# A change to a kernel

A Trainium2 kernel in raw Bass. Each change is traced through the code before it is run; then its result is given, and at the end why.

## The inputs

The reference program's inputs, by name, type and shape:

~~~text
x: float32 [32, 128, 512]
ctx_512: float32 [32, 128, 128]
g_xattn: float32 [1]
g_ffn: float32 [1]
L0_ffn_Wg1: float32 [8, 512]
L0_ffn_Wg2: float32 [8, 8]
L0_ffn_Wup: float32 [8, 256, 512]
L0_ffn_bup: float32 [8, 256]
L0_ffn_Wdown: float32 [8, 512, 256]
L0_ffn_bdown: float32 [8, 512]
~~~

## The kernel

This version passes the check below. Parts that the changes do not touch are left out, as marked.

~~~python
import concourse.bass as bass
from concourse import mybir
from contextlib import ExitStack
F32 = mybir.dt.float32
F32R = mybir.dt.float32r
BF16 = mybir.dt.bfloat16
I32 = mybir.dt.int32
U32 = mybir.dt.uint32
ALU = mybir.AluOpType
ACT = mybir.ActivationFunctionType
X_AXIS = mybir.AxisListType.X
P = 128
B, S, D = 32, 128, 512
KV, G, HD = 8, 4, 16
H = KV * G
E, HE = 8, 256
DC, HC = D // P, HE // P
# ... lines 18 to 27 left out
PAIR = 2 * E
PAD = 64
REGION = B * S + P
ROWS = E * REGION
TILES = 2 * B + E - 1
# ... lines 33 to 39 stand in the diff
EPS = 1e-5
TAB0 = 24
SPIN_FIRST = 10
SPIN_NEXT = 4
UP = 12582912.0
# ... lines 45 to 52 stand in the diff
def valid(b, n=B):
    return not isinstance(b, int) or 0 <= b < n
def wait(eng, sem, value):
    if not isinstance(value, int) or value > 0:
        eng.wait_ge(sem, value)
# ... lines 58 to 72 left out
    return out
MIX = mix_steps()
TSTEPS = MIX[-1] + 8
def mixed_at(s):
    return [m for m in range(B) if MIX[m] == s]
# ... lines 78 to 84 stand in the diff
            return stack.enter_context(nc.sbuf_tensor(name, shape, dt))
        def sem(name):
            return top.enter_context(nc.semaphore(name))
        slot_all = sb("slot_all", [P, 2 * B], F32)
        gap_all = sb("gap_all", [P, B], F32)
# ... lines 90 to 101 left out
        z_s = [sb(f"z_s{i}", [P, D], F32, p12) for i in range(RING)]
# ... lines 103 to 106 left out
        tab_e = sb("tab_e", [P, TILES], I32, p12)
        tab_r = sb("tab_r", [P, TILES], I32, p12)
        egap = sb("egap", [P, B], F32, p12)
        coef = [sb(f"coef{i}", [P, B], F32, p12) for i in range(2)]
# ... lines 111 to 113 left out
        x_in = [sb(f"x_in{i}", [P, D], F32, p1) for i in range(2)]
        c_in = [sb(f"c_in{i}", [P, P], F32, p1) for i in range(2)]
        q_perm = sb("q_perm", [P, D], F32, p1)
        q_t = [sb(f"q_t{i}", [P, D], F32, p1) for i in range(RING)]
        k_t = [sb(f"k_t{i}", [P, 2 * P], F32, p1) for i in range(RING)]
        v_aug = [sb(f"v_aug{i}", [P, KV * 32], F32, p1) for i in range(RING)]
        probs = sb("probs", [P, KV * G * S], F32, p1)
        o_sb = sb("o_sb", [P, G * S], F32, p1)
        nm_parts = sb("nm_parts", [P, D], BF16, p1)
        nm_t = [sb(f"nm_t{i}", [P, D], BF16, p1) for i in range(2)]
        nmax = [sb(f"nmax{i}", [P, H], F32, p1) for i in range(2)]
        z_t = sb("z_t", [P, D], F32, p1)
# ... lines 126 to 129 left out
        before = sb("before", [P, P], BF16, p1)
        ones_b = sb("ones_b", [P, P], BF16, p1)
        spin = sb("spin", [P, D], BF16, p1)
# ... lines 133 to 146 left out
        th_sb = sb("th_sb", [E, S], F32, p1)
# ... lines 148 to 157 left out
        x_res = [sb(f"x_res{i}", [P, D], F32, p1) for i in range(2)]
        slot_i = [sb(f"slot_i{i}", [P, 2], I32, p1) for i in range(RING)]
        z = [sb(f"z{i}", [P, D], F32, p1) for i in range(RING)]
# ... lines 161 to 166 left out
        p2 = ExitStack()
        bup = sb("bup", [P, E * HE], F32, p2)
        zh = [sb(f"zh{i}", [P, D], F32R, p2) for i in range(2)]
        zl = [sb(f"zl{i}", [P, D], F32R, p2) for i in range(2)]
        u_sb = [sb(f"u_sb{i}", [P, HE], F32, p2) for i in range(2)]
        t_sb = [sb(f"t_sb{i}", [P, HE], F32, p2) for i in range(2)]
        hh = [sb(f"hh{i}", [P, HE], F32R, p2) for i in range(2)]
# ... lines 174 to 180 stand in the diff
        back = sb("back", [P, LEVELS * PAIR], F32, pt)
        back_by = sb("back_by", [P, LEVELS * PAIR], F32, pt)
        shift = sb("shift", [P, 2 * B], F32, pt)
# ... lines 184 to 192 stand in the diff
        st_ps = top.enter_context(nc.psum_tensor("st_ps", [P, 2 * HALF], F32))
        bank_q, bank_a, bank_b, bank_c = (top.enter_context(nc.psum_tensor(f"bank_{n}", [P, 512], F32)) for n in "qabc")
        bank = [s_ps[:, 0:512], s_ps[:, 512:1024], st_ps[:, 0:512], st_ps[:, 512:1024],
                bank_q[:, :], bank_a[:, :], bank_b[:, :], bank_c[:, :]]
        const_ready = sem("const_ready")
        const_dma = sem("const_dma")
        gate_ready, spin_ready = sem("gate_ready"), sem("spin_ready")
        x_loaded = [sem(f"x_loaded{i}") for i in range(2)]
        c_loaded = [sem(f"c_loaded{i}") for i in range(2)]
        res_loaded = [sem(f"res_loaded{i}") for i in range(2)]
        w_loaded = sem("w_loaded")
        w_hi_done, w_lo_done = sem("w_hi_done"), sem("w_lo_done")
        n_stats, n_mv, n_ve, n_rs, n_done = (sem(f"n_{n}") for n in ("stats", "mv", "ve", "rs", "done"))
        v_done, parity_done, pick_done = sem("v_done"), sem("parity_done"), sem("pick_done")
        qt_done, kt_done, qt_copied, kt_copied = sem("qt_done"), sem("kt_done"), sem("qt_copied"), sem("kt_copied")
        s_done, max_done = sem("s_done"), sem("max_done")
        nm_hi, nm_lo, nmt_done, nmt_copied = sem("nm_hi"), sem("nm_lo"), sem("nmt_done"), sem("nmt_copied")
        st_done = [sem(f"st_done{i}") for i in range(2)]
        exp_done = [sem(f"exp_done{i}") for i in range(2)]
        pv_done, o_copied, on_done = sem("pv_done"), sem("o_copied"), sem("on_done")
        rden_done, att_done, res_done = (sem(n) for n in ("rden_done", "att_done", "res_done"))
        res_stored = [sem(f"res_stored{i}") for i in range(2)]
        o_stats, o_mv, o_ve, o_rs, o_shift, z_done = (
            sem(n) for n in ("o_stats", "o_mv", "o_ve", "o_rs", "o_shift", "z_done"))
        zt_done, zt_copied, lg1_done, th_done, lg2_done, lg_copied = (
            sem(n) for n in ("zt_done", "zt_copied", "lg1_done", "th_done", "lg2_done", "lg_copied"))
        top_done, idx_done, idxf_done, masks_done, m12_done, gap_done = (
            sem(n) for n in ("top_done", "idx_done", "idxf_done", "masks_done", "m12_done", "gap_done"))
# ... lines 221 to 228 stand in the diff
        tile_loaded = [sem(f"tile_loaded{i}") for i in range(RING)]
# ... lines 230 to 244 stand in the diff
        def ring4(b, q, per):
            return (b - q) * (per // 4) + per
        def scattered_all(eng):
            for b in range(B - RING, B):
                eng.wait_ge(scattered[b % RING], ring4(b, b % RING, 32))
        @block.sync
        def _(sp):
            def first_tiles():
# ... lines 253 to 255 left out
                for t in range(RING):
                    row = sp.value_load(tab_r[0:1, t:t + 1], min_val=0, max_val=ROWS - P)
                    sp.dma_start(z_s[t][:, :], slots_d[bass.ds(row, P), :]).then_inc(tile_loaded[t], 16)
            def step(s, u):
                if s == SOLO:
                    sp.wait_ge(pv_done, 2 * B)
                    sp.wait_ge(on_done, 2 * B)
                    sp.dma_start(bdn[:, :], bdn_d.to_broadcast([P, E * D])).then_inc(bdn_loaded, 16)
                b, p = s - O_LOAD, (u - O_LOAD) % 2
                if valid(b):
                    wait(sp, n_done, b - 1)
                    sp.dma_start(x_in[p][:, :], x_d[bass.ds(b, 1), :, :].rearrange("a s d -> (a s) d")).then_inc(x_loaded[p], 16)
                    wait(sp, kt_done, b - 1)
                    wait(sp, v_done, b - 1)
                    sp.dma_start(c_in[p][:, :], ctx_d[bass.ds(b, 1), :, :].rearrange("a s d -> (a s) d")).then_inc(c_loaded[p], 16)
                b, p = s - O_OUT, (u - O_OUT) % 2
                if valid(b):
                    wait(sp, z_done, b - 1)
                    wait(sp, res_stored[p], ring2(b - 2, p))
                    sp.dma_start(x_res[p][:, :], x_d[bass.ds(b, 1), :, :].rearrange("a s d -> (a s) d")).then_inc(res_loaded[p], 16)
                b = s - O_LOAD
                if valid(b):
                    wait(sp, w_lo_done, b)
                    sp.dma_start(wst[:, :], w_d[bass.ds(b, 1), :, :].rearrange("a p n -> (a p) n")).then_inc(w_loaded, 16)
# ... lines 280 to 286 stand in the diff
                    sp.wait_ge(kt_done, B)
                    sp.wait_ge(v_done, B)
                    sp.wait_ge(qt_done, B)
# ... lines 290 to 306 stand in the diff
                sp.dma_start(z_s[n % RING][:, :], slots_d[bass.ds(row, P), :]).then_inc(tile_loaded[n % RING], 16)
# ... lines 308 to 317 stand in the diff
                if 4 <= s < EARLY + RING - 3:
                    load_tile(s + 3)
                if s == 6:
                    sp.wait_ge(ends_done, 1)
                    sp.wait_ge(zero_done, 1)
                    _, found = nc.values_load_multi_w_load_instructions(
                        ends[0:1, :], engines=[mybir.EngineType.SP], min_val=0, max_val=ROWS - P,
# ... lines 325 to 346 stand in the diff
            def hold(i, n):
                wait(pool, held[i], n)
                g.tensor_tensor(tock[:, i:i + 1], tick[:, :], tick[:, :], ALU.mult).then_inc(held[i], 1)
            g.memset(spin[:, :], 0.0).then_inc(spin_ready, 1)
# ... lines 351 to 389 left out
            def tiles_up(caps, counts):
                then(g.tensor_scalar(caps, counts, 1.0 / P, 0.5 - 0.5 / P, ALU.mult, ALU.add))
                then(g.tensor_scalar(caps, caps, UP, None, ALU.add))
                then(g.tensor_scalar(caps, caps, -UP, None, ALU.add))
            def count_tiles(lo, hi):
                if lo == 0:
                    then(g.tensor_tensor(cap[:, 0:E], filled[:, SEG[0] * E:(SEG[0] + 1) * E], filled[:, 0:E],
                                         ALU.subtract))
                    then(g.tensor_scalar(cap[:, 0:E], cap[:, 0:E], float(1 - P), None, ALU.add))
# ... lines 399 to 409 left out
            def add_up(t, n, down):
                while n > down:
                    n //= 2
                    then(g.tensor_tensor(t[..., 0:n], t[..., 0:n], t[..., n:2 * n], ALU.add))
# ... lines 414 to 508 left out
            def rows_of(lo, hi):
# ... lines 510 to 520 left out
                then(g.tensor_tensor(c, c, per_level(back_by), ALU.mult))
# ... lines 522 to 525 left out
                g.tensor_copy(rows_all[:, cols], shift[:, cols]).then_inc(rows_done, 1)
            def step(s, u):
                b0, p0_ = s - O_LOAD, (u - O_LOAD) % 2
                b1, b3 = s - O_NORM, s - O_ST
                b5, p5_, q5 = s - O_GATE, (u - O_GATE) % 2, (u - O_GATE) % RING
                b7, q7 = s - O_SLOT, (u - O_SLOT) % RING
                def weight_rest(b):
                    pool.wait_ge(w_hi_done, b + 1)
                    g.tensor_tensor(w_lo[:, bass.ds(b * WCHUNK, WCHUNK)], wst[:, :],
                                    w_hi[:, bass.ds(b * WCHUNK, WCHUNK)].bitcast(F32),
                                    ALU.subtract).then_inc(w_lo_done, 1)
                if valid(b1) and s > O_OUT:
                    pool.wait_ge(nm_lo, min(b3 + 1, B))
                    weight_rest(b1)
                if valid(b5):
                    pool.wait_ge(res_loaded[p5_], ring2(b5, p5_))
                    pool.wait_ge(att_done, 2 * b5 + 2)
                    g.tensor_tensor(x_res[p5_][:, :], x_res[p5_][:, :], z[q5][:, :], ALU.add).then_inc(res_done, 1)
                if valid(b0):
                    pool.wait_ge(n_mv, b0 + 1)
                    wait(pool, n_done, b0 - 1)
                    wait(pool, n_rs, b0)
                    g.tensor_tensor(ve_n[:, :], mv_n[p0_][:, 1:2], eps[:, :], ALU.add).then_inc(n_ve, 1)
# ... lines 549 to 552 left out
                if valid(b5):
# ... lines 554 to 558 left out
                    g.tensor_tensor(ve_o[:, :], mv_o[:, 1:2], eps[:, :], ALU.add).then_inc(o_ve, 1)
                    pool.wait_ge(o_ve, b5 + 1)
                    wait(pool, z_done, b5)
                    g.tensor_tensor(rs_o[:, :], ve_o[:, :], minus_half[:, :], ALU.pow).then_inc(o_rs, 1)
                    pool.wait_ge(o_rs, b5 + 1)
                    g.tensor_scalar(shift_o[:, :], mv_o[:, 0:1], rs_o[:, 0:1], -1.0, ALU.mult,
                                    ALU.mult).then_inc(o_shift, 1)
                if valid(b7):
                    pool.wait_ge(sloti_done, b7 + 1)
                    hold(0, b7)
                    for j in range(2):
                        g.indirect_dma_start(
                            out=slots_d, out_offset=bass.IndirectOffsetOnAxis(ap=slot_i[q7][:, j:j + 1], axis=0),
                            in_=z[q7][:, :], in_offset=None).then_inc(scattered[q7], 16)
# ... lines 573 to 579 stand in the diff
                table(1, n)
            pool.wait_ge(slotall_done, B)
            scattered_all(pool)
            for b in range(B - 2, B):
                pool.wait_ge(res_stored[b % 2], ring2(b, b % 2))
            newest_tiles()
            ways_back()
# ... lines 587 to 600 stand in the diff
                                             ap=rows_all[:, 2 * m + 1 - j:2 * m + 2 - j], axis=0)
# ... lines 602 to 614 stand in the diff
                    if m == 0 or m in SEG:
                        stored_through(tiles_through(level_of(m)))
                    gather(m, level_of(m))
        @block.scalar
        def _(act):
# ... lines 620 to 627 left out
            def gate_tanh(b):
                act.wait_ge(lg1_done, b + 1)
                wait(act, lg2_done, b)
                a.activation(th_sb[:, :], bank_c[0:E, S:2 * S], ACT.Tanh).then_inc(th_done, 1)
            def gate_rows(b):
                act.wait_ge(zt_done, b + 1)
                wait(act, lg1_done, b)
                a.activation(z_t[:, :], bank_c[:, :], ACT.Copy).then_inc(zt_copied, 1)
            def finished_rows(b, q, p):
                act.wait_ge(o_shift, b + 1)
                a.activation(z[q][:, :], x_res[p][:, :], ACT.Identity, bias=shift_o[:, 0:1],
                             scale=rs_o[:, 0:1]).then_inc(z_done, 1)
            def step(s, u):
                b1, p1_, r1 = s - O_NORM, (u - O_NORM) % 2, (u - O_NORM) % RING
                b3, p3_ = s - O_ST, (u - O_ST) % 2
                b4 = s - O_OUT
                b6, p6_, q6 = s - O_ROUTE, (u - O_ROUTE) % 2, (u - O_ROUTE) % RING
                b7 = s - O_SLOT
                def exps(b, half, i):
                    act.wait_ge(st_done[half], 2 * b + i + 1)
                    if i == 0:
                        wait(act, pv_done, 2 * b + half - 1)
# ... lines 650 to 652 left out
                def o_out(b, grp):
                    act.wait_ge(pv_done, 2 * b + grp + 1)
                    wait(act, on_done, 2 * b + grp)
                    a.activation(o_sb[:, :], bank_a[:, :], ACT.Copy).then_inc(o_copied, 1)
                def queries_and_keys():
                    act.wait_ge(kt_done, b1 + 1)
                    wait(act, st_done[1], 2 * (b1 - 4) + 2)
# ... lines 660 to 662 left out
                    act.wait_ge(qt_done, b1 + 1)
                    a.activation(q_t[r1][:, :], bank_q[:, :], ACT.Copy).then_inc(qt_copied, 1)
                def weight_chunk():
                    if valid(s):
                        act.wait_ge(w_loaded, 16 * (s + 1))
                        a.activation(w_hi[:, bass.ds(s * WCHUNK, WCHUNK)], wst[:, :],
                                     ACT.Copy).then_inc(w_hi_done, 1)
                if valid(b7):
                    gate_tanh(b7)
                if valid(b6):
                    finished_rows(b6, q6, p6_)
                if valid(b4):
                    exps(b4, 1, 0)
                if valid(b6):
                    gate_rows(b6)
                if valid(b3):
                    act.wait_ge(nmt_done, b3 + 1)
                    wait(act, st_done[1], 2 * (b3 - 2) + 2)
                    a.activation(nm_t[p3_][:, :], bank_q[:, :].bitcast(BF16)[:, 0:D], ACT.Copy).then_inc(nmt_copied, 1)
# ... lines 682 to 685 left out
                if valid(b1):
                    act.wait_ge(c_loaded[p1_], ring2(b1, p1_))
                    wait(act, pv_done, 2 * (b1 - 3))
# ... lines 689 to 691 left out
                if valid(b4):
                    exps(b4, 1, 1)
                    o_out(b4, 0)
# ... lines 695 to 698 left out
                if valid(b1) and s > O_NORM:
# ... lines 700 to 702 left out
                if valid(b4):
                    o_out(b4, 1)
# ... lines 705 to 707 left out
            def hidden(t):
                p = t % 2
                act.wait_ge(ht_done, t + 1)
                wait(act, dn_done, t - 1)
                a.activation(hh[p][:, :], bank[4 + p][:, 0:HE], ACT.Copy).then_inc(hh_done, 1)
            def tile_rows(t):
                p = t % 2
                act.wait_ge(ft_done, t + 1)
                wait(act, up_done, t - 1)
                a.activation(zh[p][:, :], bank[p][:, :], ACT.Copy).then_inc(zh_done, 1)
                n = t + RING
                if n < TILES:
# ... lines 720 to 723 left out
                    if n == EARLY + RING:
                        scattered_all(act)
                        act.wait_ge(pads_done, 16 * E)
                    row = act.value_load(tab_r[0:1, n:n + 1], min_val=0, max_val=ROWS - P)
                    act.dma_start(z_s[n % RING][:, :], slots_d[bass.ds(row, P), :]
                                  ).then_inc(tile_loaded[n % RING], 16)
            def tile_tanh(t):
                p = t % 2
                act.wait_ge(u_done, t + 1)
                wait(act, ht_done, t - 1)
                a.activation(t_sb[p][:, :], u_sb[p][:, :], ACT.Tanh, scale=0.5).then_inc(tanh_done, 1)
            def tile_step(s):
                if valid(s - 3, TILES):
                    hidden(s - 3)
                if valid(s - 1, TILES):
                    tile_rows(s - 1)
# ... lines 740 to 747 stand in the diff
                    a.activation(y2[m % YRING][:, :], y2[m % YRING][:, :], ACT.Copy,
                                 scale=coef[1][:, m:m + 1]).then_inc(scaled, 1)
            b = B - 1
            gate_tanh(b - 2)
            finished_rows(b - 1, (b - 1) % RING, (b - 1) % 2)
# ... lines 753 to 778 left out
        def _(dve):
            v = nc.vector
            def constants():
                dve.wait_ge(const_ready, 20)
                dve.wait_ge(parity_done, 2)
                v.tensor_reduce(parity[:, 1:2], tooth[:, :], X_AXIS, ALU.add).then_inc(parity_done, 1)
                dve.wait_ge(parity_done, 3)
                v.tensor_scalar(parity[:, 0:1], parity[:, 1:2], -1.0, 1.0, ALU.mult, ALU.add).then_inc(parity_done, 1)
# ... lines 787 to 789 left out
            def weights_sum(b, grp):
                o = bank_b[:, :].rearrange("p (g k c) -> p g k c", g=G, c=32)
                dve.wait_ge(on_done, 2 * b + grp + 1)
                v.reciprocal(rden[:, :].rearrange("p (g k) -> p g k", g=G), o[:, :, :, HD]).then_inc(rden_done, 1)
            def attend(b, q, grp):
                o = bank_b[:, :].rearrange("p (g k c) -> p g k c", g=G, c=32)
                dve.wait_ge(rden_done, 2 * b + grp + 1)
                if grp == 0:
                    wait(dve, scattered[q], ring4(b - RING, q, 32))
                v.tensor_tensor(
# ... lines 800 to 802 left out
                    ALU.mult).then_inc(att_done, 1)
# ... lines 804 to 808 left out
            def weights_of_choices(n):
                if n == 0:
                    dve.wait_ge(exp2_done, 1)
                    then(v.tensor_scalar(coef[0][:, :], egap[:, :], 1.0, None, ALU.add))
                if n == 1:
                    then(v.reciprocal(coef[0][:, :], coef[0][:, :]))
# ... lines 815 to 817 left out
                if n == 3:
                    v.tensor_tensor(coef[1][:, :], coef[0][:, :], egap[:, :], ALU.mult).then_inc(coef_step, 1)
            def both_masks(b, p):
                dve.wait_ge(masks_done, 2 * b + 2)
                v.tensor_tensor(m12[p][:, :], m1[p][:, :], m2[p][:, :], ALU.add).then_inc(m12_done, 1)
            def place(b, counts):
                dve.wait_ge(rank_done, b + 1)
                wait(dve, run_done, b)
                v.tensor_tensor(pos[:, :], counts[:, 0:E], filled[:, bass.ds(b * E, E)], ALU.add).then_inc(pos_done, 1)
                v.tensor_tensor(filled[:, bass.ds(b * E + E, E)], filled[:, bass.ds(b * E, E)],
                                counts[:, E:2 * E], ALU.add).then_inc(run_done, 1)
# ... lines 829 to 836 left out
            def slots_out(b, q):
                dve.wait_ge(slot_done, 2 * b + 2)
                v.tensor_copy(slot_i[q][:, :], slot_f[:, :]).then_inc(sloti_done, 1)
                v.tensor_copy(slot_all[:, bass.ds(b * 2, 2)], slot_f[:, :]).then_inc(slotall_done, 1)
# ... lines 841 to 860 left out
            def step(s, u):
                b0, p0_ = s - O_LOAD, (u - O_LOAD) % 2
                b1, p1_ = s - O_NORM, (u - O_NORM) % 2
                b2, p2_ = s - O_S, (u - O_S) % 2
                b3, p3_ = s - O_ST, (u - O_ST) % 2
                b4, q4 = s - O_OUT, (u - O_OUT) % RING
                b5, p5_, q5 = s - O_GATE, (u - O_GATE) % 2, (u - O_GATE) % RING
                b6, p6_, q6 = s - O_ROUTE, (u - O_ROUTE) % 2, (u - O_ROUTE) % RING
                b7, p7_, q7 = s - O_SLOT, (u - O_SLOT) % 2, (u - O_SLOT) % RING
# ... lines 870 to 877 left out
                def statistics():
                    dve.wait_ge(x_loaded[p0_], ring2(b0, p0_))
                    wait(dve, n_mv, b0)
# ... lines 881 to 887 left out
                if valid(b3):
# ... lines 889 to 891 left out
                    wait(dve, nmt_done, b3)
# ... lines 893 to 897 left out
                if valid(b7):
                    logits(b7, p7_, bank_a)
                if valid(b5):
                    weights_sum(b5, 1)
                if valid(b7):
                    highest(b7, p7_)
                if valid(b5):
                    attend(b5, q5, 1)
                if valid(b1):
                    dve.wait_ge(n_rs, b1 + 1)
                    wait(dve, qt_done, b1)
                    v.tensor_scalar(q_perm[:, :].rearrange("s (g k d) -> s k g d", g=G, d=HD),
                                    x_in[p1_][:, :].rearrange("s (k g d) -> s k g d", g=G, d=HD),
                                    mv_n[p1_][:, 0:1], rs_n[p1_][:, :], ALU.subtract, ALU.mult).then_inc(n_done, 1)
# ... lines 912 to 915 left out
                if valid(b7):
                    choices(b7, p7_)
                if valid(b7):
                    choices_out(b7)
                if valid(b7):
                    masks(b7, p7_)
                if valid(b5):
                    dve.wait_ge(res_done, b5 + 1)
                    v.bn_stats(st_o[:, :], x_res[p5_][:, :]).then_inc(o_stats, 1)
                if valid(b7):
                    both_masks(b7, p7_)
                if valid(b5):
                    dve.wait_ge(o_stats, b5 + 1)
                    wait(dve, o_shift, b5)
# ... lines 930 to 939 stand in the diff
                    attend(b4, q4, 0)
                if valid(b7):
                    slots_out(b7, q7)
                if valid(b2):
                    maxima(3)
            pipeline(step, SOLO, RING)
            expert = {}
            def experts(t):
                if valid(t, TILES) and t not in expert:
                    dve.wait_ge(tab_in[0 if t < MIDDLE else 1], 32)
                    last = min(t + LOADS, MIDDLE if t < MIDDLE else TILES)
# ... lines 951 to 953 left out
                    expert.update(zip(range(t, last), found))
            def hidden_rest(t):
                p = t % 2
                dve.wait_ge(hh_done, t + 1)
                wait(dve, dn_done, t - 1)
                v.tensor_tensor(hl[p][:, :], bank[4 + p][:, 0:HE], hh[p][:, :].bitcast(F32),
                                ALU.subtract).then_inc(hl_done, 1)
            def rows_rest(t):
                p = t % 2
                dve.wait_ge(zh_done, t + 1)
                wait(dve, up_done, t - 1)
                v.tensor_tensor(zl[p][:, :], bank[p][:, :], zh[p][:, :].bitcast(F32),
                                ALU.subtract).then_inc(zl_done, 1)
            def biased(t):
                p = t % 2
                if t == 0:
                    dve.wait_ge(bup_loaded, 16)
                dve.wait_ge(up_done, t + 1)
                wait(dve, tanh_done, t - 1)
                v.tensor_tensor(u_sb[p][:, :], bank[2 + p][:, 0:HE], bup[:, bass.ds(expert[t] * HE, HE)],
                                ALU.add).then_inc(u_done, 1)
            def out_rows(t):
                p = t % 2
# ... lines 977 to 984 stand in the diff
                dve.wait_ge(tanh_done, t + 1)
# ... lines 986 to 1001 stand in the diff
                if valid(s - 1, TILES):
                    rows_rest(s - 1)
                if valid(s - 2, TILES):
                    biased(s - 2)
                if valid(s - 4, TILES):
                    out_rows(s - 4)
                if valid(s - 2, TILES):
                    gated(s - 2)
                experts(s - 1)
# ... lines 1011 to 1019 stand in the diff
                                           y2[m % YRING][:, :], ALU.mult, ALU.add).then_inc(mix1, 1)
            b, p = B - 1, (B - 1) % 2
            experts(0)
            weights_sum(b, 1)
# ... lines 1024 to 1028 left out
            logits(b - 2, p, bank_a)
# ... lines 1030 to 1037 left out
            v.bn_stats(st_o[:, :], x_res[p][:, :]).then_inc(o_stats, 1)
            dve.wait_ge(o_stats, b + 1)
            wait(dve, o_shift, b)
# ... lines 1041 to 1084 left out
        def _(pe):
# ... lines 1086 to 1107 left out
            def rank(b, p, counts):
                pe.wait_ge(m12_done, b + 1)
                t_.matmul(counts[:, 0:E], before[:, :], m12[p][:, :], start=True, stop=True)
                t_.matmul(counts[:, E:2 * E], ones_b[:, :], m12[p][:, :], start=True,
                          stop=True).then_inc(rank_done, 1)
            def rows_back(b, grp):
                pe.wait_ge(o_copied, 2 * b + grp + 1)
# ... lines 1115 to 1121 left out
            def step(s, u):
                b1, p1_ = s - O_NORM, (u - O_NORM) % 2
                b2, r2 = s - O_S, (u - O_S) % RING
                b3, p3_, r3 = s - O_ST, (u - O_ST) % 2, (u - O_ST) % RING
                b4, p4_, r4 = s - O_OUT, (u - O_OUT) % 2, (u - O_OUT) % RING
                b5 = s - O_GATE
                b6, q6 = s - O_ROUTE, (u - O_ROUTE) % RING
                b7, p7_ = s - O_SLOT, (u - O_SLOT) % 2
                def weighted_sum(b, r, grp):
                    pe.wait_ge(exp_done[grp], 2 * b + 2)
                    pe.wait_ge(v_done, b + 1)
                    wait(pe, o_copied, 2 * b + grp)
# ... lines 1134 to 1139 left out
                def scores(j):
# ... lines 1141 to 1144 left out
                    def part(gg):
                        for rr in range(2):
                            row, g_ = ROWS32 * (2 * half + rr), 2 * i + gg
                            last = t_.matmul(out[:, HALF * rr + 2 * P * gg:HALF * rr + 2 * P * (gg + 1)],
                                             q_t[r2][row:row + ROWS32, P * g_:P * (g_ + 1)],
                                             k_t[r2][row:row + ROWS32, :], start=True, stop=True,
                                             tile_position=(row, 0))
                        return last
                    if valid(b2):
# ... lines 1154 to 1157 left out
                        wait(pe, max_done, 4 * b2 + j - (1 if two else 0))
                        part(0)
                    if valid(b):
# ... lines 1161 to 1170 left out
                        for rr in range(2):
                            row = ROWS32 * (2 * over + rr)
                            t_.matmul(st_ps[:, HALF * rr:HALF * (rr + 1)],
                                      k_t[r][row:row + ROWS32, P * i:P * (i + 1)],
                                      q_t[r][row:row + ROWS32, :], start=True, stop=False, tile_position=(row, 0))
                    if valid(b2):
                        part(1).then_inc(s_done, 1)
                    if valid(b):
                        for rr in range(2):
                            row = ROWS32 * (2 * over + rr)
                            last = t_.matmul(st_ps[:, HALF * rr:HALF * (rr + 1)], pick[i][row:row + ROWS32, :],
                                             nm_t[p][row:row + ROWS32, :], start=False, stop=True,
                                             tile_position=(row, 0))
                        last.then_inc(st_done[over], 1)
                scores(0)
                if valid(b7):
                    pe.wait_ge(o_copied, 2 * b5 + 2)
                    gate_second(b7, bank_a)
# ... lines 1189 to 1193 left out
                if valid(b6):
                    pe.wait_ge(z_done, b6 + 1)
                    pe.wait_ge(kt_copied, 2 * b2 + 2 if valid(b2) else 2 * B)
                    wait(pe, th_done, b6)
# ... lines 1198 to 1208 left out
                if valid(b4):
                    if valid(b7):
                        pe.wait_ge(lg_copied, b7 + 1)
                    weighted_sum(b4, r4, 0)
# ... lines 1213 to 1225 stand in the diff
                        pe.wait_ge(zt_copied, b6 + 1)
# ... lines 1227 to 1232 stand in the diff
                    elif valid(b2):
                        pe.wait_ge(qt_copied, b2 + 1)
                    for g_ in range(G):
                        last = t_.transpose(bank_q[:, P * g_:P * g_ + P], q_perm[:, P * g_:P * g_ + P], ident_f[:, :])
                    last.then_inc(qt_done, 1)
# ... lines 1238 to 1244 left out
                if valid(b4):
                    if valid(b7):
                        pe.wait_ge(run_done, b7 + 1)
                    weighted_sum(b4, r4, 1)
                if valid(b6):
                    if valid(b1):
                        pe.wait_ge(kt_copied, 2 * b1 + 2)
                    gate_first(b6, 1)
            pipeline(step, SOLO, RING)
            expert = {}
            def tile_rows(t):
                p, r = t % 2, t % RING
                pe.wait_ge(tile_loaded[r], ring4(t, r, 16))
                for c in range(DC):
                    last = t_.transpose(bank[p][:, P * c:P * c + P], z_s[r][:, P * c:P * c + P], ident_f[:, :])
                last.then_inc(ft_done, 1)
            def hidden(t):
                p = t % 2
                pe.wait_ge(h_done, t + 1)
                wait(pe, y_done, t - 1)
                for c in range(HC):
                    last = t_.transpose(bank[4 + p][:, P * c:P * c + P], t_sb[p][:, P * c:P * c + P], ident_f[:, :])
                last.then_inc(ht_done, 1)
            def up(t):
                p = t % 2
                pe.wait_ge(zl_done, t + 1)
                o = bank[2 + p][:, 0:HE]
                for c in range(DC):
                    cols = bass.ds(expert[t] * (DC * HE) + c * HE, HE)
# ... lines 1274 to 1277 left out
            def down(t):
                p = t % 2
                pe.wait_ge(hl_done, t + 1)
                o = bank[4 + p][:, :]
                for c in range(HC):
                    cols = bass.ds(expert[t] * (HC * D) + (DOWN0 + c * D), D)
# ... lines 1284 to 1287 left out
            def experts(t):
                if valid(t, TILES):
                    if t == MIDDLE:
                        pe.wait_ge(tab_in[1], 32)
                    expert[t] = expert_of(pe, t)
            def tile_step(s):
                experts(s - 2)
                if valid(s - 1, TILES):
                    tile_rows(s - 1)
                if valid(s - 3, TILES):
# ... lines 1298 to 1377 left out
~~~

## The check

Each version is built for the chip and then run in the instruction-level simulator with its race detector on. The run must end, and the outputs must be finite and agree with the reference within bounds. A version can fail by a data race, a semaphore race, a deadlock, NaN or inf, wrong values, a read of memory that it has not written, or a refusal by the build. The simulator fills memory that was never written with NaN and refuses most reads of bytes that still belong to an earlier tile.

## Change 1, to the kernel above

~~~diff
--- before.py
+++ after.py
@@ -33,7 +33,8 @@
 EARLY = 2 * SEG[0] - (E - 1)
 MIDDLE = 2 * SEG[KNOWN - 1]
 PARTS = ((0, MIDDLE), (MIDDLE, TILES))
-LATE = B - 4
+YBUF = 3
+OWN = TILES - 2
 WCHUNK = 512
 WCOLS = E * (DC * HE + HC * D)
 DOWN0 = E * DC * HE
@@ -45,8 +46,7 @@
 O_LOAD, O_NORM, O_S, O_ST, O_OUT, O_GATE, O_ROUTE, O_SLOT = range(8)
 STEPS = B + O_SLOT
 SOLO = B - 1 + O_GATE
-YRING = 5
-RRING = 5
+YRING = 7
 LAG = 9
 RING = 4
 LOADS = 4
@@ -78,7 +78,6 @@
 def block_kernel(nc, x_d, ctx_d, gx_d, gf_d, wg1_d, wg2_d, w_d, bup_d, bdn_d, out_d):
     slots_d = nc.dram_tensor("slots", (ROWS, D), F32, kind="Internal").ap()
     y_d = nc.dram_tensor("expert_out", (TILES * P, D), F32, kind="Internal").ap()
-    x2_d = nc.dram_tensor("x2_scratch", (B, S, D), F32, kind="Internal").ap()
     top = ExitStack()
     with top:
         def sb(name, shape, dt, stack=top):
@@ -174,7 +173,7 @@
         hl = [sb(f"hl{i}", [P, HE], F32R, p2) for i in range(2)]
         y_sb = [sb(f"y_sb{i}", [P, D], F32, p2) for i in range(2)]
         bdn = sb("bdn", [P, E * D], F32, p2)
-        r_in = [sb("r_in0", [P, D], F32, p2)]
+        zeros = sb("zeros", [P, D], F32, p2)
         pt = ExitStack()
         low = sb("low", [P, GROUPS], F32, pt)
         from_slot = sb("from_slot", [P, LEVELS * PAIR], F32, pt)
@@ -184,9 +183,9 @@
         newest = [sb(f"newest{i}", [P, PAD + GROUPS], F32, pt) for i in range(2)]
         cells = sb("cells", [P, (LEVELS - 1) * 2 * GAP * PAIR], F32, pt)
         pt.close()
-        r_in += [sb(f"r_in{i}", [P, D], F32, p2) for i in range(1, RRING)]
         y1 = [sb(f"y1_{i}", [P, D], F32, p2) for i in range(YRING)]
         y2 = [sb(f"y2_{i}", [P, D], F32, p2) for i in range(YRING)]
+        y_sb += [sb(f"y_sb{i}", [P, D], F32, p2) for i in range(2, YBUF)]
         p2.close()
         p12.close()
         s_ps = top.enter_context(nc.psum_tensor("s_ps", [P, 2 * HALF], F32))
@@ -221,8 +220,7 @@
         rank_done, pos_done, run_done, slot_done, sloti_done, slotall_done = (
             sem(n) for n in ("rank_done", "pos_done", "run_done", "slot_done", "sloti_done", "slotall_done"))
         scattered = [sem(f"scattered{i}") for i in range(RING)]
-        bup_loaded, bdn_loaded, late_half, late_done = (
-            sem(n) for n in ("bup_loaded", "bdn_loaded", "late_half", "late_done"))
+        bup_loaded, bdn_loaded = sem("bup_loaded"), sem("bdn_loaded")
         tab_step, zero_done, ends_done, pads_done, exp2_done, coef_step, rows_done = (
             sem(n) for n in ("tab_step", "zero_done", "ends_done", "pads_done", "exp2_done", "coef_step", "rows_done"))
         tab_in = [sem(f"tab_in{i}") for i in range(2)]
@@ -230,15 +228,18 @@
         ft_done, zh_done, zl_done, up_done, u_done, tanh_done, h_done = (
             sem(n) for n in ("ft_done", "zh_done", "zl_done", "up_done", "u_done", "tanh_done", "h_done"))
         ht_done, hh_done, hl_done, dn_done, y_done = (sem(n) for n in ("ht_done", "hh_done", "hl_done", "dn_done", "y_done"))
-        y_stored = [sem(f"y_stored{i}") for i in range(2)]
+        y_stored = [sem(f"y_stored{i}") for i in range(YBUF + TILES - OWN)]
         held = [sem(f"held{i}") for i in range(1)]
         y1_loaded = [sem(f"y1_loaded{i}") for i in range(YRING)]
         y2_loaded = [sem(f"y2_loaded{i}") for i in range(YRING)]
-        r_loaded = [sem(f"r_loaded{i}") for i in range(RRING)]
-        mix1, scaled, mix2 = sem("mix1"), sem("scaled"), sem("mix2")
-        stored = [sem(f"stored{i}") for i in range(RRING)]
+        mix1, scaled = sem("mix1"), sem("scaled")
+        added = [sem(f"added{i}") for i in range(YRING)]
         def expert_of(eng, t):
             return eng.value_load(tab_e[0:1, bass.ds(t, 1)], min_val=0, max_val=E - 1)
+        def out_of(t):
+            return y_sb[t % YBUF] if t < OWN else z_s[(t + 1) % RING]
+        def store_of(t):
+            return t % YBUF if t < OWN else YBUF + t - OWN
         block = top.enter_context(nc.Block())
         def ring2(b, p, per=16):
             return (b - p) * (per // 2) + per
@@ -280,7 +281,7 @@
                 b, p = s - O_GATE, (u - O_GATE) % 2
                 if valid(b):
                     sp.wait_ge(res_done, b + 1)
-                    sp.dma_start(x2_d[bass.ds(b, 1), :, :].rearrange("a s d -> (a s) d"), x_res[p][:, :]).then_inc(res_stored[p], 16)
+                    sp.dma_start(out_d[bass.ds(b, 1), :, :].rearrange("a s d -> (a s) d"), x_res[p][:, :]).then_inc(res_stored[p], 16)
                 if s == SOLO - 2:
                     sp.wait_ge(w_lo_done, B)
                     sp.wait_ge(n_done, B)
@@ -290,17 +291,6 @@
                     sp.dma_start(bup[:, :], bup_d.to_broadcast([P, E * HE])).then_inc(bup_loaded, 16)
                     first_tiles()
             pipeline(step, SOLO + 1, RING)
-            def load_residual(m):
-                wait(sp, stored[m % RRING], 16 * (m // RRING))
-                sp.dma_start(r_in[m % RRING][:, :], x2_d[m:m + 1, :, :].rearrange("a s d -> (a s) d")
-                             ).then_inc(r_loaded[m % RRING], 16)
-            def store_mixed(m):
-                if m < LATE:
-                    sp.wait_ge(mix2, m + 1)
-                else:
-                    sp.wait_ge(late_done, m - LATE + 1)
-                sp.dma_start(out_d[m:m + 1, :, :].rearrange("a s d -> (a s) d"), r_in[m % RRING][:, :]
-                             ).then_inc(stored[m % RRING], 16)
             def load_tile(n):
                 sp.wait_ge(ft_done, n - RING + 1)
                 row = sp.value_load(tab_r[0:1, n:n + 1], min_val=0, max_val=ROWS - P)
@@ -308,10 +298,10 @@
             for n in range(RING, RING + 3):
                 load_tile(n)
             for s in range(TSTEPS):
-                t, p = s - 4, s % 2
+                t = s - 4
                 if valid(t, TILES):
                     sp.wait_ge(y_done, t + 1)
-                    sp.dma_start(y_d[t * P:(t + 1) * P, :], y_sb[p][:, :]).then_inc(y_stored[p], 16)
+                    sp.dma_start(y_d[t * P:(t + 1) * P, :], out_of(t)[:, :]).then_inc(y_stored[store_of(t)], 16)
                 if s == EARLY - 3:
                     scattered_all(sp)
                     sp.wait_ge(pads_done, 16 * E)
@@ -325,22 +315,9 @@
                         skip_runtime_bounds_check_because="an expert's rows end within its region")
                 if 6 <= s < 6 + E // 2:
                     for row in found[2 * (s - 6):2 * (s - 5)]:
-                        sp.dma_start(slots_d[bass.ds(row, P), :], r_in[0][:, :]).then_inc(pads_done, 16)
-                if 20 <= s < 20 + RRING:
-                    if s == 20:
-                        sp.wait_ge(rows_done, 2)
-                        scattered_all(sp)
-                        sp.wait_ge(pads_done, 16 * E)
-                        for b in range(B - 2, B):
-                            sp.wait_ge(res_stored[b % 2], ring2(b, b % 2))
-                    load_residual(s - 20)
-                for m in mixed_at(s - 3):
-                    store_mixed(m)
-                for m in mixed_at(s - 6):
-                    if m + RRING < B:
-                        load_residual(m + RRING)
-            for q in range(RRING):
-                sp.wait_ge(stored[q], 16 * len(range(q, B, RRING)))
+                        sp.dma_start(slots_d[bass.ds(row, P), :], zeros[:, :]).then_inc(pads_done, 16)
+            for q in range(YRING):
+                sp.wait_ge(added[q], 16 * len(range(q, B, YRING)))
         @block.gpsimd
         def _(pool):
             g = nc.gpsimd
@@ -573,7 +550,7 @@
                 if s == SOLO:
                     pool.wait_ge(st_done[1], 2 * B)
                     pool.wait_ge(on_done, 2 * B)
-                    g.memset(r_in[0][:, :], 0.0).then_inc(zero_done, 1)
+                    g.memset(zeros[:, :], 0.0).then_inc(zero_done, 1)
             pipeline(step, STEPS, RING)
             pool.wait_ge(run_done, B)
             for n in range(11):
@@ -587,14 +564,16 @@
             rows_of(0, 1)
             rows_of(1, LEVELS)
             def stored_through(n):
-                for p in range(2):
-                    pool.wait_ge(y_stored[p], ring2(n - 1 - (n - 1 - p) % 2, p))
+                for q in range(YBUF):
+                    pool.wait_ge(y_stored[q], 16 * len(range(q, min(n, OWN), YBUF)))
+                for t in range(OWN, n):
+                    pool.wait_ge(y_stored[store_of(t)], 16)
             def gather(m, n):
-                for j, (y, done, read) in enumerate(((y2, y2_loaded, mix1), (y1, y1_loaded, mix2))):
-                    if m - YRING < LATE:
-                        wait(pool, read, m - YRING + 1)
+                for j, (y, done) in enumerate(((y2, y2_loaded), (y1, y1_loaded))):
+                    if j == 0:
+                        wait(pool, mix1, m - YRING + 1)
                     else:
-                        pool.wait_ge(late_done, m - YRING - LATE + 1)
+                        wait(pool, added[m % YRING], 16 * (m // YRING))
                     g.indirect_dma_start(out=y[m % YRING][:, :], out_offset=None,
                                          in_=y_d[0:tiles_through(n) * P, :],
                                          in_offset=bass.IndirectOffsetOnAxis(
@@ -602,13 +581,9 @@
                                          ).then_inc(done[m % YRING], 16)
             for s in range(TSTEPS):
                 for m in mixed_at(s - 2):
-                    if m >= LATE:
-                        continue
-                    pool.wait_ge(r_loaded[m % RRING], 16 * (m // RRING + 1))
                     pool.wait_ge(mix1, m + 1)
-                    pool.wait_ge(h_done, min(s - 1, TILES))
-                    g.tensor_tensor(r_in[m % RRING][:, :], r_in[m % RRING][:, :], y1[m % YRING][:, :],
-                                    ALU.add).then_inc(mix2, 1)
+                    g.dma_start(out_d[m:m + 1, :, :].rearrange("a s d -> (a s) d"), y1[m % YRING][:, :],
+                                accum_op=ALU.add).then_inc(added[m % YRING], 16)
                 for m in mixed_at(s + 4):
                     if m == 0:
                         pool.wait_ge(rows_done, 2)
@@ -740,8 +715,6 @@
                 if valid(s - 2, TILES):
                     tile_tanh(s - 2)
                 for m in mixed_at(s):
-                    if m >= LATE:
-                        continue
                     if m == 0:
                         act.wait_ge(coef_step, 4)
                     act.wait_ge(y2_loaded[m % YRING], 16 * (m // YRING + 1))
@@ -930,10 +903,10 @@
                     v.bn_aggr(mv_o[:, :], st_o[:, :]).then_inc(o_mv, 1)
                 if valid(b2):
                     maxima(2)
+                if valid(b4):
+                    weights_sum(b4, 0)
                 if valid(b7):
                     place(b7, bank_a)
-                if valid(b4):
-                    weights_sum(b4, 0)
                 if valid(b7):
                     slots(b7, p7_)
                 if valid(b4):
@@ -977,8 +950,9 @@
                 if t == 0:
                     dve.wait_ge(bdn_loaded, 16)
                 dve.wait_ge(dn_done, t + 1)
-                wait(dve, y_stored[p], ring2(t - 2, p))
-                v.scalar_tensor_tensor(y_sb[p][:, :], bank[4 + p][:, :], 0.5, bdn[:, bass.ds(expert[t] * D, D)],
+                if YBUF <= t < OWN:
+                    dve.wait_ge(y_stored[t % YBUF], 16 * (t // YBUF))
+                v.scalar_tensor_tensor(out_of(t)[:, :], bank[4 + p][:, :], 0.5, bdn[:, bass.ds(expert[t] * D, D)],
                                        ALU.mult, ALU.add).then_inc(y_done, 1)
             def gated(t):
                 p = t % 2
@@ -986,16 +960,6 @@
                 wait(dve, ht_done, t - 1)
                 v.scalar_tensor_tensor(t_sb[p][:, :], t_sb[p][:, :], 1.0, u_sb[p][:, :], ALU.add,
                                        ALU.mult).then_inc(h_done, 1)
-            def mixed_late(m):
-                i, y, r = m - LATE, m % YRING, m % RRING
-                dve.wait_ge(r_loaded[r], 16 * (m // RRING + 1))
-                dve.wait_ge(y2_loaded[y], 16 * (m // YRING + 1))
-                v.scalar_tensor_tensor(r_in[r][:, :], y2[y][:, :], coef[1][:, m:m + 1], r_in[r][:, :],
-                                       ALU.mult, ALU.add).then_inc(late_half, 1)
-                dve.wait_ge(late_half, i + 1)
-                dve.wait_ge(y1_loaded[y], 16 * (m // YRING + 1))
-                v.scalar_tensor_tensor(r_in[r][:, :], y1[y][:, :], coef[0][:, m:m + 1], r_in[r][:, :],
-                                       ALU.mult, ALU.add).then_inc(late_done, 1)
             def tile_step(s):
                 if valid(s - 3, TILES):
                     hidden_rest(s - 3)
@@ -1011,9 +975,6 @@
                 if 20 <= s < 24:
                     weights_of_choices(s - 20)
                 for m in mixed_at(s - 1):
-                    if m >= LATE:
-                        mixed_late(m)
-                        continue
                     dve.wait_ge(scaled, m + 1)
                     dve.wait_ge(y1_loaded[m % YRING], 16 * (m // YRING + 1))
                     v.scalar_tensor_tensor(y1[m % YRING][:, :], y1[m % YRING][:, :], coef[0][:, m:m + 1],
@@ -1213,13 +1174,12 @@
                 if valid(b6):
                     gate_first(b6, 0)
                 scores(2)
-                if valid(b7):
-                    pe.wait_ge(o_copied, 2 * b4 + 1)
-                    rank(b7, p7_, bank_a)
                 if valid(b4):
                     if valid(b5):
                         pe.wait_ge(att_done, 2 * b5 + 2)
                     rows_back(b4, 0)
+                if valid(b7) and not valid(b1):
+                    rank(b7, p7_, bank_a)
                 if valid(b1):
                     pe.wait_ge(c_loaded[p1_], ring2(b1, p1_))
                     if valid(b6):
@@ -1227,6 +1187,8 @@
                     elif valid(b2):
                         pe.wait_ge(kt_copied, 2 * b2 + 2)
                     t_.transpose(bank_c[:, 0:P], c_in[p1_][:, :], ident_f[:, :]).then_inc(kt_done, 1)
+                    if valid(b7):
+                        rank(b7, p7_, bank_a)
                     pe.wait_ge(n_done, b1 + 1)
                     if valid(b3):
                         pe.wait_ge(nmt_copied, b3 + 1)
~~~

### Trace

1. The hunks, in order.
- Constants: `LATE` and `RRING` go. `YBUF = 3`, `OWN = TILES - 2` and `YRING = 7` come in.
- DRAM: `x2_d` is gone.
- SBUF: `zeros` replaces `r_in0`. `r_in1..4` go, `y1` and `y2` have 7 tiles each, and `y_sb[2]` comes after them.
- Semaphores: `late_*`, `r_loaded`, `mix2` and `stored` go. `y_stored` has 5 entries and `added[7]` is new. Helpers `out_of` and `store_of` are added.
- SP: the residual is stored to `out_d`, y stores use `out_of`, pads read `zeros`, residual loads and mixed stores go, and the end waits on `added`.
- Pool: memset of `zeros`; new `stored_through` and `gather` waits; an accumulating DMA replaces the add.
- ACT and DVE: the `LATE` branches go. In DVE `weights_sum(b4, 0)` precedes `place`, and `out_rows` waits differently.
- PE: `rank` moves after `rows_back`, and for valid b1 after the `kt_done` transpose.

2. Space. `zeros` takes the place and size of `r_in0`. After `pt.close()` there were 4+5+5 = 14 tiles of 2 KiB; now there are 7+7+1 = 15. Growth is at most 2048 bytes per partition. The total cannot be formed from the printed lines.

3. Semaphores. Removed: 2+5+1+5 = 13. Added: 3 (`y_stored`), 4 (loaded rings) and 7 (`added`) = 14. The net is +1. The printed ones come to roughly 130.

4. Does `rank` overwrite `bank_a` before ACT has copied it? The removed wait was `o_copied >= 2*b4+1`. `rows_back(b4, 0)` starts with `pe.wait_ge(o_copied, 2 * b + grp + 1)`, the same number, and now precedes `rank`. The case valid(b7) with invalid b4 needs s ≥ 36, while `pipeline(step, SOLO, RING)` has SOLO = 36, so its last step is 35 with b4 = 31. At s = 33..35, b1 is invalid and the first `rank` site is used; at 7..32 the second. Each block gets exactly one rank. The next write, `weighted_sum(b4, r4, 1)`, still waits on `run_done >= b7+1`, which `place` gives after reading counts.

5. Can the new order deadlock? DVE at s = 20 waits in `weights_sum(16, 0)` for `on_done >= 33`, which `rows_back(16, 0)` gives. That needs `att_done >= 32`, from `attend(15, .., 1)`, earlier in the DVE step, and `o_copied >= 33` from ACT. PE then needs `c_loaded` and `zt_copied`, neither fed by `place`; `gate_rows(b6)` stands early in ACT's step. `m12_done` comes from `both_masks`, before `place`. The `n_done` wait is after `rank`, and its producer is before `place`. There is no cycle. `rden` is rewritten only after `on_done`, which lies behind `att_done` for the previous reader.

6. Output tiles. `out_rows(3)` waits `y_stored[0] >= 16`, one earlier store; t = 35 waits slot 2 for 176, and stores 2, 5, ..., 32 are 11; t = 68 waits slot 2 for 352, 22 stores. A slot's next store is issued only after `y_done`, hence after that wait, so two stores on one semaphore are never in flight together. The Trainium skill's page "DMA: Bandwidth & Descriptors" warns that two in-flight DMAs sharing a semaphore let a partial count pass; this ring avoids that.

7. t = 69 goes to `z_s[70 % 4 = 2]`, which holds tile 70's input. Is that input already read? DVE `rows_rest(70)` at step 71 waits `zh_done >= 71`, and ACT's copy waited `ft_done >= 71`, the end of the transposes from `z_s[2]`. `out_rows(69)` is at step 73 in DVE. Closed. t = 70 goes to `z_s[3]`, last used by tile 67; tile 71 does not exist. `store_of` gives 3 and 4, inside five entries.

8. `stored_through(71)`: q = 0, 1, 2 count range(q, 69, 3), 23 each, 368; then tiles 69 and 70 wait 16 each. All counts match what SP issues.

9. Gathers. For m = 7: y2 waits `mix1 >= 1`, y1 waits `added[0] >= 16`. For m = 31: slot 3, y2 waits `mix1 >= 25` and y1 waits `added[3] >= 64`, for m = 3, 10, 17, 24. Is the accumulate of m-7 issued earlier on Pool? It is at step MIX[m-7]+2, the gather at MIX[m]-4. The old ring needed the same for m-5, as `mix2` was also produced by Pool at MIX+2. With an increasing schedule, m-7 is looser. `mix_steps` is in left-out lines, so whether it reads `YRING` is not seen.

10. Last blocks on ACT: m ≥ 28 now waits for `y2_loaded` in ACT at MIX[m]. DVE used to wait for the same loads one step later. ACT's mixing stands at the end of the step, after `hidden`; DVE's `out_rows` at step MIX+1 also precedes its mixing. Step 73 suffices for tile 70, and DVE's old wait implies at least that timing. `coef_step >= 4` is waited at m = 0.

11. Accumulation into `out_d`. The base value is `x_res` after the residual add, formerly put in `x2_d`. Pool waits `res_stored` at ring2(30,0) = 256 and ring2(31,1) = 256, all 16 stores per parity, before the tile loop. The accumulate waits `mix1 >= m+1`, so y1 is final. The Trainium skill states that accumulate in a DMA is allowed only from GpSimd, and that it must not meet another access of the same bytes; each row block gets one store, waited for, then one accumulate. No address repeats. The SP end waits are 16·5 for q = 0..3 and 16·4 for q = 4..6, 32 DMAs.

12. Removed SP waits covered `r_in1..4` over the `pt` bytes. Those bytes are now y tiles: the m = 0 gather waits `rows_done >= 2`, and Pool has already waited for the scatters and `res_stored`. `zeros` is never rewritten, so dropping the reload removes the need to wait for pads there.

13. `y_sb[2]` is the one new buffer written early: DVE writes it at step 6, without `rows_done`. It starts 14 tiles, 28 KiB, above the base of `pt`. A conflict would need `cells` or a late-used `p1` buffer such as `z` or `x_res` to reach there. The p2 buffers up to `zeros` come to 46 KiB, so it starts 74 KiB above the p1 base. The printed p1 buffers sum to roughly 61 KiB, and what is left out looks small in part but is not shown. `GAP` and `LEVELS` are also unseen. This stays open without a printed line making it a fault.

14. Weighing: the counts close, and the moved `rank` keeps its bank guard through `rows_back`. The riskiest new access on printed lines is the DVE write into `z_s[2]` for tile 69, closed by `dve.wait_ge(zh_done, t + 1)` of tile 70. What remains is the unseen reach of the memory under `y_sb[2]`, where a data race would appear first. The forecast is a pass.

Verdict before the run: it passes the check (chance of passing: 78 in 100).

### Result

The version passed the check. It also gave the right result on a Trainium2 chip.

## Why change 1 passed

A near version failed with a semaphore race:

~~~text
SemaphoreRace: SP (I-893) increments semaphore 198:y_stored0 from 368 to 384 and is not ordered after Pool (I-2371)'s wait for it >= 368, which can be met by SP (I-887) (incremented it to 368) and also by this update: on hardware the wait may pass after either.
~~~

From that version to this one:

~~~diff
--- before.py
+++ after.py
@@ -229,5 +229,5 @@
             sem(n) for n in ("ft_done", "zh_done", "zl_done", "up_done", "u_done", "tanh_done", "h_done"))
         ht_done, hh_done, hl_done, dn_done, y_done = (sem(n) for n in ("ht_done", "hh_done", "hl_done", "dn_done", "y_done"))
-        y_stored = [sem(f"y_stored{i}") for i in range(YBUF)]
+        y_stored = [sem(f"y_stored{i}") for i in range(YBUF + TILES - OWN)]
         held = [sem(f"held{i}") for i in range(1)]
         y1_loaded = [sem(f"y1_loaded{i}") for i in range(YRING)]
@@ -239,4 +239,6 @@
         def out_of(t):
             return y_sb[t % YBUF] if t < OWN else z_s[(t + 1) % RING]
+        def store_of(t):
+            return t % YBUF if t < OWN else YBUF + t - OWN
         block = top.enter_context(nc.Block())
         def ring2(b, p, per=16):
@@ -300,5 +302,5 @@
                 if valid(t, TILES):
                     sp.wait_ge(y_done, t + 1)
-                    sp.dma_start(y_d[t * P:(t + 1) * P, :], out_of(t)[:, :]).then_inc(y_stored[t % YBUF], 16)
+                    sp.dma_start(y_d[t * P:(t + 1) * P, :], out_of(t)[:, :]).then_inc(y_stored[store_of(t)], 16)
                 if s == EARLY - 3:
                     scattered_all(sp)
@@ -564,5 +566,7 @@
             def stored_through(n):
                 for q in range(YBUF):
-                    pool.wait_ge(y_stored[q], 16 * len(range(q, n, YBUF)))
+                    pool.wait_ge(y_stored[q], 16 * len(range(q, min(n, OWN), YBUF)))
+                for t in range(OWN, n):
+                    pool.wait_ge(y_stored[store_of(t)], 16)
             def gather(m, n):
                 for j, (y, done) in enumerate(((y2, y2_loaded), (y1, y1_loaded))):
~~~

The weakest place is the last two stores. `out_rows` guards reuse only `if YBUF <= t < OWN`, with `OWN` = 69. Tiles 69 and 70 leave from `z_s`, so DVE waits for no earlier y store before them.

In the near version their stores still used `y_stored[t % YBUF]`. `y_stored0` serves tiles 0, 3, ..., 66: 23 stores, 368. Tile 69's store is the 24th, 368 to 384, as the message says of I-893. I-887 is then tile 66's store. Nothing orders tile 69's store after Pool's wait for 368, nor after the increments of tile 66's store that the wait counts, so increments of both may meet it while part of tile 66's rows is missing from `y_d`. Tile 70 behind tile 67 on `y_stored[1]` can also be two stores in flight, but Pool never waits there for the 368 between them, and the message does not name it.

Here `store_of(t)` gives 3 and 4, each with one store and one wait for 16. For t < 69, `dve.wait_ge(y_stored[t % YBUF], 16 * (t // YBUF))` comes before `y_done`, and SP waits for that before issuing the next store. One semaphore thus never has two stores in flight.

The rule is in the message. The Trainium skill's DMA page gives its hardware ground: engines finish independently, so a later DMA can fill the count. The near version on a chip: not run.

The trace in hindsight. The forecast was right. Step 6 decided it: the DVE wait before `y_done` keeps two stores of one slot apart. Its argument covers t < 69 only. Steps 7 and 8 give tiles 69 and 70 as entries 3 and 4 with single waits of 16, but never say that sharing a ring entry there would race; step 14 names the `z_s[2]` write as riskiest instead.



Step 4's "Each block gets exactly one rank" is printed only for blocks 0 to 28; 29 to 31 and the body of `pipeline` are left out. Step 9 rests on an unseen `mix_steps`, step 13 on unseen buffers and on p1 and p2 sharing a base. The pass settles space and, in the simulator, the early write to `y_sb[2]`.

To carry over. When the last DMAs of a ring move to other buffers and so lose the buffer-reuse wait, check whether they still increment the ring's semaphores: without that wait, two DMAs can be in flight on one count that another engine waits for.
